# A change to a kernel

A Trainium2 kernel in raw Bass. Each change is traced through the code before it is run; then its result is given, and at the end why.

## The inputs

From the reference program:

~~~python
kernel_name = 'mk_seq_postln_d1_jaxref_r8_8ce2a7'
~~~

The reference program's inputs, by name, type and shape:

~~~text
L0_attn_x: float32 [8, 256, 256]
L0_attn_Wq1: float32 [256, 256]
L0_attn_Wq2: float32 [256, 256]
L0_attn_Wk: float32 [256, 256]
L0_attn_Wv: float32 [256, 256]
L0_attn_Wlam: float32 [256, 16]
L0_attn_Wo: float32 [256, 256]
L0_ffn_router_weight: float32 [8, 256]
L0_ffn_sh_gate: float32 [1024, 256]
L0_ffn_sh_up: float32 [1024, 256]
L0_ffn_sh_down: float32 [256, 1024]
L0_ffn_r_gate: float32 [128, 256]
L0_ffn_r_up: float32 [128, 256]
L0_ffn_r_down: float32 [256, 128]
~~~

## The kernel

This version passes the check below. Parts that the changes do not touch are left out, as marked.

~~~python
from contextlib import ExitStack
import concourse.bass as bass
from concourse import mybir
P = 128
B, T, D = 8, 256, 256
HEADS = 16
HEAD_DIM = D // HEADS
QHEADS = 2 * HEADS
INTER, MOE_INTER, ROUTED = 1024, 128, 8
TT = T // P
DK = D // P
FF_UNITS = (INTER + MOE_INTER) // P
SHARED_UNITS = INTER // P
QK_BLOCKS = 3 * D // P
Q_BLOCKS = 2 * D // P
QK_JOBS = QK_BLOCKS // 2
BLOCK_HEADS = P // HEAD_DIM
PROJ_COLS = 4 * D + HEADS
Q_PARTS = (0, 0, 0, 1, 1, 2)
K_PARTS = (0, 1, 2, 0, 1, 0)
SLOTS = len(Q_PARTS)
K_RUNS = ((5, 1), (3, 2), (0, 3))
STACK_LOADS = SLOTS + len(K_RUNS)
STACK_ROWS = SLOTS * HEAD_DIM
MAX_PARTS = 2
GROUPS = 8
CONSTS = 5
ROUTER_STEPS = 5
NEWTON = 3
NORM_STATS_STEPS = 2 * TT + 3
LN_STEPS = NORM_STATS_STEPS + (TT + 1) * NEWTON
V_COLS = 32
RING = 3
S_UNITS = QHEADS // 4 + QHEADS // 2
T_UNITS = 3 * GROUPS
DOWN_CHUNKS = 4
QK_AT, SHARED_AT, X1T_AT, ROUTER_AT, ROUTED_AT = (5, 9, 20), (2, 7, 11, 14), 12, 16, 18
FF_LAST_MAX, FF_MAX, FF_SCORES, FF_Y0, FF_Y1, FF_YT = range(0, 1), range(1, 5), range(5, 6), range(6, 7), range(7, 8), range(8, 9)
SPLIT_AT = 3
PROJ_CHUNKS = QK_JOBS + 1
W_PROJ = PROJ_CHUNKS
W_OUT = W_PROJ + 1
W_ROUTER = W_OUT + 1
SCALE = float(HEAD_DIM) ** -0.5
NEG = -3.0e38
EPS = 1e-5
RSQRT_SEED = float(0x5F3759DF - 0x400000)
# ... lines 48 to 51 left out
ALU = mybir.AluOpType
ACT = mybir.ActivationFunctionType
AX_X = mybir.AxisListType.X
def build_layer(nc, x, xT, w_proj, w_out, w_gu, w_down, w_router, out):
    with ExitStack() as ctx:
        def sb(name, shape, dt=F32):
            return ctx.enter_context(nc.sbuf_tensor(name, shape, dt))
        def sem(name):
            return ctx.enter_context(nc.semaphore(name))
        scratch = nc.dram_tensor("qk_parts_dram", [3, HEAD_DIM, BLOCK_HEADS, QK_BLOCKS, T], BF16, kind="Internal").ap()
# ... lines 62 to 65 left out
        wr_hi, wr_lo = sb("wr_hi", [P, DK, P], F32R), sb("wr_lo", [P, DK, P], F32R)
        ident = sb("ident", [P, P])
# ... lines 68 to 89 left out
        x1T_hi, x1T_lo = sb("x1T_hi", [P, DK, T], F32R), sb("x1T_lo", [P, DK, T], F32R)
# ... lines 91 to 97 left out
        logitT = sb("logitT", [ROUTED, T])
        top8 = sb("top8", [P, TT, 8])
        comb = sb("comb", [P, 6, TT])
        z2 = sb("z2", [P, TT, D])
# ... lines 102 to 107 left out
        GU_PIECES = ((1, slice(0, gu_cols), prob_flat[:, DK * PROJ_COLS:DK * PROJ_COLS + gu_cols]),
# ... lines 109 to 111 left out
        DOWN_PIECES = ((slice(0, FF_UNITS - RING), wd_raw[:, :, :]), (slice(FF_UNITS - RING, FF_UNITS), gate_t[:, :, :]))
        W_GATE_UP = len(GU_PIECES)
        W_DOWN = W_GATE_UP + len(DOWN_PIECES)
        def proj_chunk(c):
            return slice(c * 2 * P, (c + 1) * 2 * P if c < QK_JOBS else PROJ_COLS)
        ring = [ctx.enter_context(nc.psum_tensor(f"ring{k}", [P, 512], F32)) for k in range(RING)]
        ybank = [ctx.enter_context(nc.psum_tensor(f"ybank{k}", [P, 512], F32)) for k in range(2)]
        misc = ctx.enter_context(nc.psum_tensor("misc", [P, 512], F32))
        ff = [ctx.enter_context(nc.psum_tensor(f"ff{k}", [P, 512], F32)) for k in range(2)]
# ... lines 121 to 141 left out
        gu_full, gate_th_done, gate_done, h_done, h_hi_done, h_lo_done = (sem(n) for n in ("gu_full", "gate_th_done", "gate_done", "h_done", "h_hi_done", "h_lo_done"))
        logitT_full, logitT_done, logit_full, top_done, top_exp_done = (sem(n) for n in ("logitT_full", "logitT_done", "logit_full", "top_done", "top_exp_done"))
        shared_full, routed_full, z2_shared_done, z2_done, out_done = (sem(n) for n in ("shared_full", "routed_full", "z2_shared_done", "z2_done", "out_done"))
        router_step, norm2_step = sem("router_step"), sem("norm2_step")
        ATTN_STEPS = 1 + 3 * TT + LN_STEPS
        def is_first(b):
            return isinstance(b, int) and b == 0
        def qk_bank(b, n):
            return misc if is_first(b) and n == QK_JOBS - 1 else ybank[(n + 1) % 2]
        def own_wait(eng):
            eng.sem_inc(wait_passed, 1)
        block = ctx.enter_context(nc.Block())
        @block.sync
        def _(sp):
# ... lines 156 to 161 left out
            def store_part(b, n, p):
                sp.wait_ge((qk_h_done, qk_m_done, qk_l_done)[p], b * QK_JOBS + n + 1)
                sp.dma_start(scratch[p].rearrange("d r b t -> r d b t")[:, :, 2 * n:2 * n + 2, :],
                             parts[:, p, 2 * n:2 * n + 2, :]).then_inc(parts_stored[p], 16)
            def store_parts(b, jobs):
                for n in jobs:
                    for p in range(3):
                        store_part(b, n, p)
# ... lines 170 to 178 left out
            def load_max(b):
                for p, made in enumerate((max_h_done, max_l_done)):
                    sp.wait_ge(made, b + 1)
                    sp.dma_start(q_stack[STACK_ROWS + p:STACK_ROWS + p + 1, :, :, :], max_parts[:, p, :]).then_inc(max_loaded, 16)
# ... lines 183 to 187 left out
            def store_out(b):
                sp.wait_ge(out_done, (b + 1) * TT)
                own_wait(sp)
                sp.dma_start(out[b].rearrange("(t p) d -> p t d", p=P), out_t[:, :, :]).then_inc(out_stored, 16)
            def iteration(i, has_next=True, has_last=True):
                if has_next and not is_first(i):
                    load_xt(i + 1)
                load_x(i)
                if has_next:
                    store_parts(i + 1, range(QK_JOBS - 1))
                load_max(i)
                if has_next:
                    store_parts(i + 1, range(QK_JOBS - 1, QK_JOBS))
                if is_first(i):
                    for n, (units, raw) in enumerate(DOWN_PIECES):
                        sp.dma_start(raw, w_down.rearrange("(n p) d -> p n d", p=P)[:, units, :]).then_inc(wd_loaded[n], 16)
                if has_last:
                    store_out(i - 2)
                if has_next:
                    sp.wait_ge(t_full, (i + 1) * T_UNITS)
                    for p in range(3):
                        load_stacks(i + 1, p)
# ... lines 210 to 216 left out
            sp.wait_ge(consts_made, 1)
            sp.dma_start(wr_raw[:, :, 0:ROUTED], w_router.rearrange("(k p) n -> p k n", p=P)).then_inc(wr_loaded, 16)
            for n, p in ((0, 0), (1, 0), (0, 1), (2, 0), (1, 1), (2, 1), (0, 2), (1, 2), (2, 2)):
                store_part(0, n, p)
# ... lines 221 to 234 left out
        def _(pool):
            pool.memset(z2[:, :, :], 0.0).then_inc(consts_made, 1)
            pool.wait_ge(consts_made, 1)
            pool.memset(k_stack[STACK_ROWS:STACK_ROWS + MAX_PARTS, :, :, :], 1.0).then_inc(const_step, 1)
            pool.wait_ge(const_step, 1)
            pool.memset(ident[:, :], 0.0).then_inc(const_step, 1)
            pool.memset(ident_b[:, :], 0.0).then_inc(const_step, 1)
            pool.memset(mask_b[:, :], 0.0).then_inc(const_step, 1)
# ... lines 243 to 247 left out
            pool.affine_select(out=mask_b[:, :], in_=mask_b[:, :], compare_op=ALU.is_ge, fill=NEG, base=0,
                               pattern=[[-1, P]], channel_multiplier=1).then_inc(consts_made, 1)
            pool.memset(v_ones[:, :, :, HEAD_DIM:HEAD_DIM + 1], 1.0).then_inc(consts_made, 1)
            def third_parts(b):
                if not is_first(b):
                    pool.wait_ge(parts_stored[2], b * (16 * QK_JOBS))
                for n in range(QK_JOBS):
                    pool.wait_ge(qk_m_done, b * QK_JOBS + n + 1)
                    view = "p (b t) -> p b t"
                    pool.tensor_tensor(parts[:, 2, 2 * n:2 * n + 2, :], rest[:, n, :].rearrange(view, b=2),
                                       parts[:, 1, 2 * n:2 * n + 2, :], ALU.subtract).then_inc(qk_l_done, 1)
            def split_weight(n, lo, raw, hi):
                pool.wait_ge(mlp_w_hi_done, n)
                pool.tensor_tensor(lo, raw, hi.bitcast(F32), ALU.subtract).then_inc(mlp_w_lo_done, 1)
            def h_rests(b, units):
                for n in units:
                    pool.wait_ge(h_hi_done, b * FF_UNITS + n + 1)
                    pool.tensor_tensor(h_lo[:, n, :], h_full[:, n % RING, :], h_hi[:, n, :].bitcast(F32),
                                       ALU.subtract).then_inc(h_lo_done, 1)
            def causal(b, groups):
                for g in groups:
                    first = prob[:, g % RING, 0:2, :].rearrange("p x (h q) -> p (x h) q", h=2)[:, :, 0:P]
                    last = prob[:, g % RING, 2, :].rearrange("p (h q) -> p h q", q=P)
                    for units, v in ((2, first), (3, last)):
                        pool.wait_ge(exp_done, b * T_UNITS + 3 * g + units)
                        own_wait(pool)
                        pool.affine_select(out=v, in_=v, compare_op=ALU.is_ge, fill=0.0, base=0,
                                           pattern=[[0, 4], [1, P]], channel_multiplier=-1).then_inc(causal_done, 1)
            def iteration(i, has_next, has_prev):
                if is_first(i):
                    for n, (k, cols, raw) in enumerate(GU_PIECES):
                        split_weight(n + 1, wg_lo[:, k, cols], raw, wg_hi[:, k, cols])
                if has_next:
                    third_parts(i + 1)
                last = FF_MAX[-1]
                if has_prev:
                    h_rests(i - 1, range(last))
                causal(i, range(0, 1))
                if has_prev:
                    h_rests(i - 1, range(last, last + 1))
                causal(i, range(1, GROUPS))
                if has_prev:
                    h_rests(i - 1, range(last + 1, FF_UNITS))
                if is_first(i):
                    for n, (units, raw) in enumerate(DOWN_PIECES):
                        split_weight(W_GATE_UP + n + 1, wd_lo[:, units, :], raw, wd_hi[:, units, :])
# ... lines 294 to 301 left out
        def _(act):
            def copy(o, i):
                return nc.scalar.activation(o, i, ACT.Copy)
            def split_xt(b):
                act.wait_ge(xt_loaded, (b + 1) * 16)
                copy(xt_hi[:, :, :], xt_raw[:, :, :]).then_inc(xt_hi_done, 1)
            def first_part(b, n):
                act.wait_ge(qk_full, b * QK_JOBS + n + 1)
                copy(parts[:, 0, 2 * n:2 * n + 2, :], qk_bank(b, n)[:, :].rearrange("p (b t) -> p b t", b=2)).then_inc(qk_h_done, 1)
            def second_part(b, n):
                act.wait_ge(qk_rest_done, b * QK_JOBS + n + 1)
                copy(parts[:, 1, 2 * n:2 * n + 2, :], rest[:, n, :].rearrange("p (b t) -> p b t", b=2)).then_inc(qk_m_done, 1)
            def values(b, t):
                act.wait_ge(v_full, b * TT + t + 1)
                copy(v_ones[:, t, :, 0:HEAD_DIM], ring[1 + t][:, 0:D].rearrange("p (h d) -> p h d", h=HEADS)).then_inc(v_copied, 1)
                act.activation(lam_th[:, t, :], ring[1 + t][:, D:D + HEADS], ACT.Tanh, scale=0.5).then_inc(v_done, 1)
            def max_first(b):
                act.wait_ge(maxT_full, b + 1)
                if not is_first(b):
                    act.wait_ge(max_loaded, b * (16 * MAX_PARTS))
                copy(max_parts[:, 0, :], misc[0:QHEADS, 0:T]).then_inc(max_h_done, 1)
            def exps(b, g, units=range(3)):
                for u in units:
                    act.wait_ge(t_full, b * T_UNITS + 3 * g + u + 1)
                    if u == 0 and g >= RING:
                        act.wait_ge(pv_full, b * GROUPS + g - RING + 1)
                    act.activation(prob[:, g % RING, u, :], ring[u][:, :], ACT.Exp, scale=SCALE).then_inc(exp_done, 1)
            def gate_tanh(b, n):
                act.wait_ge(gu_full, b * FF_UNITS + n + 1)
                if is_first(b) and n == 0:
                    act.wait_ge(mlp_w_lo_done, W_DOWN)
                if n >= RING:
                    act.wait_ge(h_done, b * FF_UNITS + n - RING + 1)
                act.activation(gate_t[:, n % RING, :], ff[n % 2][:, 0:T], ACT.Tanh, scale=0.5).then_inc(gate_th_done, 1)
            def h_first(b, n):
                act.wait_ge(h_done, b * FF_UNITS + n + 1)
                copy(h_hi[:, n, :], h_full[:, n % RING, :]).then_inc(h_hi_done, 1)
            def gate_tanhs(b, units):
                for n in units:
                    gate_tanh(b, n)
            def mlp_units(b, units):
                for n in units:
                    gate_tanh(b, n)
                    if n > 0:
                        h_first(b, n - 1)
            def yT_first(b):
                act.wait_ge(yT_full, b + 1)
                copy(yT_hi[:, :, :], misc[:, :].rearrange("p (k t) -> p k t", k=DK)).then_inc(yT_hi_done, 1)
            def residual(b):
                act.wait_ge(x1_done, (b + 1) * TT)
                if not is_first(b):
                    act.wait_ge(out_done, b * TT)
                copy(z2[:, :, :], x1[:, :, :]).then_inc(residual_done, 1)
            def x1T_first(b):
                act.wait_ge(x1T_full, b + 1)
                copy(x1T_hi[:, :, :], misc[:, :].rearrange("p (k t) -> p k t", k=DK)).then_inc(x1T_hi_done, 1)
            def router(b):
                act.wait_ge(logitT_full, b + 1)
                copy(logitT[:, :], ff[0][0:ROUTED, 0:T]).then_inc(logitT_done, 1)
            def router_exp(b):
                act.wait_ge(router_step, b * ROUTER_STEPS + 1)
                act.activation(comb[:, 1, :], comb[:, 0, :], ACT.Exp).then_inc(top_exp_done, 1)
            def iteration(i, has_next=True, has_prev=True):
                if has_next:
                    split_xt(i + 1)
                    for p in range(2):
                        act.wait_ge(parts_stored[p], (i + 1) * (16 * QK_JOBS))
                for u in range(S_UNITS):
                    if is_first(i) and u == QK_AT[0] + 3:
                        for n, (k, cols, raw) in enumerate(GU_PIECES):
                            split_weight(wg_hi[:, k, cols], raw, wg_loaded[n], mlp_w_hi_done)
                    if has_next:
                        if u in QK_AT:
                            first_part(i + 1, QK_AT.index(u))
                        if u - 2 in QK_AT[:-1]:
                            second_part(i + 1, QK_AT.index(u - 2))
                    if has_prev:
                        if u == X1T_AT:
                            x1T_first(i - 1)
                        if u == ROUTER_AT:
                            router(i - 1)
                max_first(i)
                if has_prev:
                    mlp_units(i - 1, FF_LAST_MAX)
                    router_exp(i - 1)
                if has_next:
                    second_part(i + 1, QK_JOBS - 1)
                if has_prev:
                    mlp_units(i - 1, FF_MAX)
                if is_first(i):
                    act.wait_ge(mlp_w_lo_done, 1)
                exps(i, 0)
                if has_prev:
                    h_first(i - 1, FF_MAX[-1])
                exps(i, 1)
                if has_prev:
                    gate_tanhs(i - 1, FF_SCORES)
                for g in range(2, GROUPS):
                    exps(i, g)
                if is_first(i):
                    for n, (units, raw) in enumerate(DOWN_PIECES):
                        split_weight(wd_hi[:, units, :], raw, wd_loaded[n], mlp_w_hi_done)
                if has_prev:
                    residual(i - 1)
                    mlp_units(i - 1, FF_Y0)
                    mlp_units(i - 1, FF_Y1)
                yT_first(i)
                if has_prev:
                    mlp_units(i - 1, FF_YT)
                if has_next:
                    for t in range(TT):
                        values(i + 1, t)
                if has_prev:
                    h_first(i - 1, FF_UNITS - 1)
            def split_weight(hi, raw, loaded, done=w_hi_done):
                act.wait_ge(loaded, 16)
                copy(hi, raw).then_inc(done, 1)
            split_xt(0)
            for c in range(QK_JOBS):
# ... lines 421 to 436 left out
                iteration(i)
            iteration(B - 1, has_next=False)
            x1T_first(B - 1)
            router(B - 1)
            mlp_units(B - 1, range(1))
            router_exp(B - 1)
            mlp_units(B - 1, range(1, FF_UNITS))
# ... lines 444 to 446 left out
        def _(pe):
            def product(o, lhs_hi, lhs_lo, rhs_hi, rhs_lo, first, last):
                pe.matmul(o, lhs_lo, rhs_hi, start=first, stop=False)
                pe.matmul(o, lhs_hi, rhs_lo, start=False, stop=False)
                return pe.matmul(o, lhs_hi, rhs_hi, start=False, stop=last)
            def qk_job(b, n):
                if n == 0:
                    pe.wait_ge(xt_hi_done, b + 1)
                    pe.wait_ge(xt_lo_done, b + 1)
                if is_first(b):
                    pe.wait_ge(w_hi_done, n + 1)
                    pe.wait_ge(w_lo_done, n + 1)
                elif n == QK_JOBS - 1:
                    pe.wait_ge(qk_rest_done, b * QK_JOBS + 1)
                elif not isinstance(b, int) or b > 1:
                    if n == 0:
                        pe.wait_ge(y2_done, (b - 1) * TT)
                    else:
                        pe.wait_ge(z1_done, b - 1)
                for h in range(2):
                    f = slice((2 * n + h) * P, (2 * n + h + 1) * P)
                    for k in range(DK):
                        mm = product(qk_bank(b, n)[:, h * T:(h + 1) * T], wp_hi[:, k, f], wp_lo[:, k, f],
                                     xt_hi[:, k, :], xt_lo[:, k, :], k == 0, k == DK - 1)
                mm.then_inc(qk_full, 1)
            def v_job(b, t):
                q = slice(t * P, (t + 1) * P)
                w = slice(3 * D, PROJ_COLS)
                for k in range(DK):
                    mm = product(ring[1 + t][:, 0:D + HEADS], xt_hi[:, k, q], xt_lo[:, k, q], wp_hi[:, k, w], wp_lo[:, k, w],
                                 k == 0, k == DK - 1)
                mm.then_inc(v_full, 1)
            def k_head(rows, h, tokens):
                return k_stack[rows, h % BLOCK_HEADS, h // BLOCK_HEADS, tokens]
            def q_head(rows, h, tokens):
                return q_stack[rows, h % BLOCK_HEADS, h // BLOCK_HEADS, tokens]
            def q_pair(rows, n, tokens):
                h = 2 * n
                return q_stack[rows, h % BLOCK_HEADS:h % BLOCK_HEADS + 2, h // BLOCK_HEADS, tokens]
# ... lines 486 to 550 left out
            def y_jobs(b, t):
                for k, (done, full) in enumerate(((y1_done, y1_full), (y2_done, y2_full))):
                    if t == 0:
                        pe.wait_ge(yv_done, b * GROUPS + (k + 1) * (GROUPS // 2))
                        pe.wait_ge(yv_done, b * GROUPS + GROUPS - 1 + k)
                    else:
                        pe.wait_ge(done, b * TT + t)
                    for j in range(4):
                        mm = pe.transpose(ybank[k][:, j * P:(j + 1) * P], yv[:, 4 * k + j, t * P:(t + 1) * P], ident[:, :])
                    mm.then_inc(full, 1)
            def yT_job(b):
                pe.wait_ge(max_l_done, b + 1)
                for t in range(TT):
                    pe.wait_ge(y_done, b * TT + t + 1)
                    for k in range(DK):
                        mm = pe.transpose(misc[:, k * T + t * P:k * T + (t + 1) * P], y1[:, t, k * P:(k + 1) * P], ident[:, :])
                mm.then_inc(yT_full, 1)
            def wo_job(b):
                pe.wait_ge(yT_hi_done, b + 1)
                pe.wait_ge(yT_lo_done, b + 1)
                pe.wait_ge(y1_done, (b + 1) * TT)
                if is_first(b):
                    pe.wait_ge(w_hi_done, W_OUT)
                    pe.wait_ge(w_lo_done, W_OUT)
                for t in range(TT):
                    q = slice(t * P, (t + 1) * P)
                    for k in range(DK):
                        mm = product(ybank[0][:, t * D:(t + 1) * D], yT_hi[:, k, q], yT_lo[:, k, q], wo_hi[:, k, :], wo_lo[:, k, :],
                                     k == 0, k == DK - 1)
                mm.then_inc(wo_full, 1)
            def x1T_job(b):
                pe.wait_ge(yT_lo_done, b + 1)
                for t in range(TT):
                    pe.wait_ge(x1_done, b * TT + t + 1)
                    for k in range(DK):
                        mm = pe.transpose(misc[:, k * T + t * P:k * T + (t + 1) * P], x1[:, t, k * P:(k + 1) * P], ident[:, :])
                mm.then_inc(x1T_full, 1)
            def gu_units(b, units):
                for n in units:
                    if n == 0:
                        pe.wait_ge(x1T_hi_done, b + 1)
                        pe.wait_ge(x1T_lo_done, b + 1)
                        pe.wait_ge(logitT_done, b + 1)
                        pe.wait_ge(z2_done, (b + 1) * TT)
                    if n == 1:
                        pe.wait_ge(top_done, (b + 1) * TT)
                    if is_first(b) and n == 0:
                        pe.wait_ge(mlp_w_lo_done, W_GATE_UP)
                    if n > 1:
                        pe.wait_ge(h_done, b * FF_UNITS + n - 1)
                    for j in range(2):
                        f = slice((2 * n + j) * P, (2 * n + j + 1) * P)
                        for k in range(DK):
                            mm = product(ff[n % 2][:, j * T:(j + 1) * T], wg_hi[:, k, f], wg_lo[:, k, f], x1T_hi[:, k, :], x1T_lo[:, k, :],
                                         k == 0, k == DK - 1)
                    mm.then_inc(gu_full, 1)
            def router_job(b):
                pe.wait_ge(x1T_hi_done, b + 1)
                pe.wait_ge(x1T_lo_done, b + 1)
                if not is_first(b):
                    pe.wait_ge(h_done, b * FF_UNITS)
                else:
                    pe.wait_ge(w_hi_done, W_ROUTER)
                    pe.wait_ge(w_lo_done, W_ROUTER)
                for k in range(DK):
                    mm = product(ff[0][:, 0:T], wr_hi[:, k, :], wr_lo[:, k, :], x1T_hi[:, k, :], x1T_lo[:, k, :], k == 0, k == DK - 1)
                mm.then_inc(logitT_full, 1)
            def logit_job(b):
                if not is_first(b):
                    pe.wait_ge(z2_shared_done, b)
                pe.wait_ge(logitT_done, b + 1)
                own_wait(pe)
                for t in range(TT):
                    mm = pe.transpose(ff[1][:, t * ROUTED:(t + 1) * ROUTED], logitT[:, t * P:(t + 1) * P], ident[0:ROUTED, 0:ROUTED])
                mm.then_inc(logit_full, 1)
            def down(bank, t, units, first, last):
                for n in units:
                    q = slice(t * P, (t + 1) * P)
                    mm = product(bank[:, t * D:(t + 1) * D], h_hi[:, n, q], h_lo[:, n, q], wd_hi[:, n, :], wd_lo[:, n, :],
                                 n == first, n == last)
                return mm
            def shared_chunk(b, c):
                half = SHARED_UNITS * TT // DOWN_CHUNKS
                t, n = divmod(c * half, SHARED_UNITS)
                if c == 0:
                    pe.wait_ge(h_lo_done, (b + 1) * FF_UNITS)
                mm = down(ff[1], t, range(n, n + half), 0, SHARED_UNITS - 1)
                if c == DOWN_CHUNKS - 1:
                    mm.then_inc(shared_full, 1)
            def routed_job(b, last=False):
                if last:
                    pe.wait_ge(h_done, (b + 1) * FF_UNITS)
                else:
                    pe.wait_ge(logitT_done, b + 2)
                for t in range(TT):
                    mm = down(ff[0], t, range(SHARED_UNITS, FF_UNITS), SHARED_UNITS, FF_UNITS - 1)
                mm.then_inc(routed_full, 1)
            def iteration(i, has_next=True, has_prev=True, has_last=True):
                pe.wait_ge(stack_loaded, (i + 1) * (16 * STACK_LOADS))
                for u in range(S_UNITS):
                    s_unit(i, u)
                    if has_next and u in QK_AT:
                        qk_job(i + 1, QK_AT.index(u))
                    if has_last and u in SHARED_AT:
                        shared_chunk(i - 2, SHARED_AT.index(u))
                    if has_prev and u == X1T_AT:
                        x1T_job(i - 1)
                    if has_prev and u == ROUTER_AT:
                        router_job(i - 1)
                    if has_last and u == ROUTED_AT:
                        routed_job(i - 2)
                if has_prev:
                    gu_units(i - 1, FF_LAST_MAX)
                    logit_job(i - 1)
                max_job(i, has_prev)
                if has_prev:
                    gu_units(i - 1, FF_MAX)
                pe.wait_ge(max_loaded, (i + 1) * (16 * MAX_PARTS))
                for g in range(GROUPS + 2):
                    if g < GROUPS:
                        t_group(i, g)
                    if g == 0 and has_prev:
                        gu_units(i - 1, FF_SCORES)
                    if g >= 2:
                        pv_group(i, g - 2, has_next)
                y_jobs(i, 0)
                if has_prev:
                    gu_units(i - 1, FF_Y0)
                y_jobs(i, 1)
                if has_prev:
                    gu_units(i - 1, FF_Y1)
                yT_job(i)
                if has_prev:
                    gu_units(i - 1, FF_YT)
                if has_next:
                    for t in range(TT):
                        v_job(i + 1, t)
                wo_job(i)
            for n in range(QK_JOBS):
                qk_job(0, n)
# ... lines 691 to 698 left out
            with pe.Fori(2, B - 1) as i:
                iteration(i)
            iteration(B - 1, has_next=False)
            for c in range(DOWN_CHUNKS):
                shared_chunk(B - 2, c)
            x1T_job(B - 1)
            router_job(B - 1)
            routed_job(B - 2)
            gu_units(B - 1, FF_LAST_MAX)
            logit_job(B - 1)
            gu_units(B - 1, range(1, FF_UNITS))
            for c in range(DOWN_CHUNKS):
                shared_chunk(B - 1, c)
            routed_job(B - 1, last=True)
        @block.vector
        def _(dve):
            def stepper(semaphore, done):
                count = [done]
                def step(ins):
                    count[0] = count[0] + 1
                    ins.then_inc(semaphore, 1)
                def settle():
                    dve.wait_ge(semaphore, count[0])
                return step, settle
            def norm_stats(which, z, step, settle):
                stats, mv = ln_stats[:, which], ln_mv[:, which]
                half_var, r, seed = ln_t[:, which, 0, :], ln_t[:, which, 1, :], ln_i[:, which, :]
                for t in range(TT):
                    step(dve.bn_stats(stats[:, t, :], z[:, t, :]))
                settle()
                own_wait(dve)
                for t in range(TT):
                    step(dve.bn_aggr(mv[:, t, :], stats[:, t, :]))
                settle()
                step(dve.tensor_scalar(half_var, mv[:, :, 1], EPS, 0.5, ALU.add, ALU.mult))
                settle()
                step(dve.tensor_scalar(seed, half_var.bitcast(I32), 1, None, ALU.logical_shift_right))
                settle()
                step(dve.tensor_scalar(r.bitcast(I32), seed, -1.0, RSQRT_SEED, ALU.mult, ALU.add))
            def norm_newton(which, step, settle):
                half_var, r, a = ln_t[:, which, 0, :], ln_t[:, which, 1, :], ln_t[:, which, 2, :]
                settle()
                for t in range(TT):
                    step(dve.scalar_tensor_tensor(a[:, t:t + 1], r[:, t:t + 1], r[:, t:t + 1], half_var[:, t:t + 1], ALU.mult, ALU.mult))
                settle()
                step(dve.scalar_tensor_tensor(r, a, 1.5, r, ALU.subtract, ALU.mult, reverse0=True))
            def norm_apply(which, z, y, y_sem, step, settle):
                settle()
                for t in range(TT):
                    dve.tensor_scalar(y[:, t, :], z[:, t, :], ln_mv[:, which, t, 0:1], ln_t[:, which, 1, t:t + 1], ALU.subtract,
                                      ALU.mult).then_inc(y_sem, 1)
            def split_xt(b):
                dve.wait_ge(xt_hi_done, b + 1)
                dve.tensor_tensor(xt_lo[:, :, :], xt_raw[:, :, :], xt_hi[:, :, :].bitcast(F32), ALU.subtract).then_inc(xt_lo_done, 1)
            def qk_rest(b, n):
                dve.wait_ge(qk_h_done, b * QK_JOBS + n + 1)
                dve.tensor_tensor(rest[:, n, :].rearrange("p (b t) -> p b t", b=2), qk_bank(b, n)[:, :].rearrange("p (b t) -> p b t", b=2),
                                  parts[:, 0, 2 * n:2 * n + 2, :], ALU.subtract).then_inc(qk_rest_done, 1)
# ... lines 757 to 765 left out
            def max_second(b):
                dve.wait_ge(max_h_done, b + 1)
                dve.tensor_tensor(max_parts[:, 1, :], misc[0:QHEADS, 0:T], max_parts[:, 0, :], ALU.subtract).then_inc(max_l_done, 1)
            def mlp_unit(b, n):
                dve.wait_ge(gate_th_done, b * FF_UNITS + n + 1)
                dve.scalar_tensor_tensor(gate_t[:, n % RING, :], gate_t[:, n % RING, :], 1.0, ff[n % 2][:, 0:T], ALU.add,
                                         ALU.mult).then_inc(gate_done, 1)
                dve.wait_ge(gate_done, b * FF_UNITS + n + 1)
                if n >= RING:
                    dve.wait_ge(h_lo_done, b * FF_UNITS + n - RING + 1)
                dve.scalar_tensor_tensor(h_full[:, n % RING, :], gate_t[:, n % RING, :], 0.5, ff[n % 2][:, T:2 * T], ALU.mult,
                                         ALU.mult).then_inc(h_done, 1)
            def evacuate_pv(b, g):
                dve.wait_ge(pv_full, b * GROUPS + g + 1)
                dve.tensor_copy(yv[:, g, :], ybank[g % 2][:, 0:T]).then_inc(yv_done, 1)
            def normalize_y(b, t, step, settle):
                def heads(bank):
                    return bank[:, :].rearrange("p (h c) -> p h c", c=V_COLS)
                def wide(r):
                    return r.unsqueeze(2).to_broadcast([P, HEADS, HEAD_DIM])
# ... lines 786 to 792 left out
                dve.tensor_tensor(y1[:, t, :].rearrange(view, h=HEADS), heads(ybank[0])[:, :, 0:HEAD_DIM], wide(recip[:, 0, :]),
                                  ALU.mult).then_inc(y1_done, 1)
                settle()
                dve.tensor_tensor(y2[:, t, :].rearrange(view, h=HEADS), heads(ybank[1])[:, :, 0:HEAD_DIM], wide(recip[:, 2, :]),
                                  ALU.mult).then_inc(y2_done, 1)
                dve.wait_ge(y1_done, b * TT + t + 1)
                dve.wait_ge(y2_done, b * TT + t + 1)
                dve.tensor_tensor(y1[:, t, :], y1[:, t, :], y2[:, t, :], ALU.subtract).then_inc(y_done, 1)
            def yT_second(b):
                dve.wait_ge(yT_hi_done, b + 1)
                dve.tensor_tensor(yT_lo[:, :, :], misc[:, :].rearrange("p (k t) -> p k t", k=DK), yT_hi[:, :, :].bitcast(F32),
                                  ALU.subtract).then_inc(yT_lo_done, 1)
            def add_input(b):
                dve.wait_ge(wo_full, b + 1)
                dve.wait_ge(x_loaded, (b + 1) * 16)
                dve.tensor_tensor(z1[:, :, :], ybank[0][:, :].rearrange("p (t d) -> p t d", t=TT), x_in[:, :, :], ALU.add).then_inc(z1_done, 1)
                dve.wait_ge(z1_done, b + 1)
            def x1T_second(b):
                dve.wait_ge(x1T_hi_done, b + 1)
                dve.tensor_tensor(x1T_lo[:, :, :], misc[:, :].rearrange("p (k t) -> p k t", k=DK), x1T_hi[:, :, :].bitcast(F32),
                                  ALU.subtract).then_inc(x1T_lo_done, 1)
            def router_top(b, step):
                dve.wait_ge(logit_full, b + 1)
                own_wait(dve)
                for t in range(TT):
                    dve.max(top8[:, t, :], ff[1][:, t * ROUTED:(t + 1) * ROUTED]).then_inc(top_done, 1)
                dve.wait_ge(top_done, (b + 1) * TT)
                step(dve.tensor_tensor(comb[:, 0, :], top8[:, :, 1], top8[:, :, 0], ALU.subtract))
            def router_sum(b, step, settle):
                dve.wait_ge(top_exp_done, b + 1)
                step(dve.tensor_scalar(comb[:, 2, :], comb[:, 1, :], 1.0, None, ALU.add))
                settle()
                step(dve.reciprocal(comb[:, 3, :], comb[:, 2, :]))
                settle()
                step(dve.tensor_tensor(comb[:, 4, :], comb[:, 1, :], comb[:, 3, :], ALU.mult))
                settle()
                step(dve.tensor_tensor(comb[:, 5, :], comb[:, 3, :], comb[:, 4, :], ALU.add))
            def add_shared(b):
                dve.wait_ge(shared_full, b + 1)
                dve.wait_ge(residual_done, b + 1)
                dve.tensor_tensor(z2[:, :, :], ff[1][:, :].rearrange("p (t d) -> p t d", t=TT), z2[:, :, :], ALU.add).then_inc(z2_shared_done, 1)
            def add_routed(b):
                dve.wait_ge(routed_full, b + 1)
                dve.wait_ge(z2_shared_done, b + 1)
                dve.wait_ge(router_step, (b + 1) * ROUTER_STEPS)
                for t in range(TT):
                    dve.scalar_tensor_tensor(z2[:, t, :], ff[0][:, t * D:(t + 1) * D], comb[:, 5, t:t + 1], z2[:, t, :], ALU.mult,
                                             ALU.add).then_inc(z2_done, 1)
                dve.wait_ge(z2_done, (b + 2) * TT)
            def second_norm_end(b, step, settle):
                if not is_first(b):
                    dve.wait_ge(out_stored, (b + 1) * 16)
                norm_apply(1, z2, out_t, out_done, step, settle)
            def iteration(i, has_next=True, has_prev=True, has_last=True):
# ... lines 847 to 849 left out
                if has_next:
                    dve.wait_ge(qk_l_done, (i + 1) * QK_JOBS)
                if has_prev:
                    before = stepper(attn_step, i * ATTN_STEPS - LN_STEPS + NORM_STATS_STEPS)
# ... lines 854 to 877 left out
                if has_prev:
                    for n in FF_LAST_MAX:
                        mlp_unit(i - 1, n)
                if has_next:
                    qk_rest(i + 1, QK_JOBS - 1)
                if has_prev:
                    router_sum(i - 1, *router_steps)
                    for n in FF_MAX:
                        mlp_unit(i - 1, n)
                    for n in FF_SCORES:
                        mlp_unit(i - 1, n)
                for g in range(GROUPS):
                    if g == 0 and is_first(i):
                        dve.wait_ge(mlp_w_lo_done, W_GATE_UP)
                    evacuate_pv(i, g)
# ... lines 893 to 913 left out
            def split_weight(n, lo, raw, hi):
                dve.wait_ge(w_hi_done, n)
                dve.tensor_tensor(lo, raw, hi.bitcast(F32), ALU.subtract).then_inc(w_lo_done, 1)
# ... lines 917 to 928 left out
            with dve.Fori(2, B - 1) as i:
                iteration(i)
            iteration(B - 1, has_next=False)
            def last_norm(b):
                norm2 = stepper(norm2_step, b * LN_STEPS)
                norm_stats(1, z2, *norm2)
                for _ in range(NEWTON):
                    norm_newton(1, *norm2)
                second_norm_end(b, *norm2)
            first = stepper(attn_step, B * ATTN_STEPS - LN_STEPS + NORM_STATS_STEPS)
            for _ in range(NEWTON):
                norm_newton(0, *first)
            dve.wait_ge(residual_done, B - 1)
            norm_apply(0, z1, x1, x1_done, *first)
            add_shared(B - 2)
            x1T_second(B - 1)
            add_routed(B - 2)
            last_router = stepper(router_step, (B - 1) * ROUTER_STEPS)
            router_top(B - 1, last_router[0])
            mlp_unit(B - 1, 0)
            router_sum(B - 1, *last_router)
            for n in range(1, 4):
                mlp_unit(B - 1, n)
            last_norm(B - 2)
            for n in range(4, FF_UNITS):
                mlp_unit(B - 1, n)
            add_shared(B - 1)
            add_routed(B - 1)
            last_norm(B - 1)
_OUT = ((B, T, D), "float32")
def kernel(**inputs):
    import numpy as np
    import concourse.bacc as bacc
    from concourse.bass_utils import run_bass_kernel_spmd
    a = {n[len("L0_"):]: np.asarray(v) for n, v in inputs.items()}
    gate = np.concatenate([a["ffn_sh_gate"], a["ffn_r_gate"]]).reshape(FF_UNITS, 1, P, D)
    up = np.concatenate([a["ffn_sh_up"], a["ffn_r_up"]]).reshape(FF_UNITS, 1, P, D)
    arrays = {
        "x": a["attn_x"],
        "xT": a["attn_x"].transpose(0, 2, 1),
        "w_proj": np.concatenate([a["attn_Wq1"], a["attn_Wq2"], a["attn_Wk"], a["attn_Wv"], a["attn_Wlam"]], axis=1),
        "w_out": a["attn_Wo"],
        "w_gu": np.concatenate([gate, up], axis=1).reshape(2 * FF_UNITS * P, D).T,
        "w_down": np.concatenate([a["ffn_sh_down"], a["ffn_r_down"]], axis=1).T,
        "w_router": a["ffn_router_weight"].T,
    }
    arrays = {n: np.ascontiguousarray(v) for n, v in arrays.items()}
    nc = bacc.Bacc("TRN2", target_bir_lowering=False, num_devices=1)
    args = {n: nc.dram_tensor(n, v.shape, mybir.dt.from_np(v.dtype), kind="ExternalInput").ap() for n, v in arrays.items()}
    out = nc.dram_tensor("out", _OUT[0], F32, kind="ExternalOutput").ap()
    build_layer(nc, out=out, **args)
    return run_bass_kernel_spmd(nc, [arrays], core_ids=[0]).results[0]["out"]
~~~

## The check

Each version is built for the chip and then run in the instruction-level simulator with its race detector on. The run must end, and the outputs must be finite and agree with the reference within bounds. A version can fail by a data race, a semaphore race, a deadlock, NaN or inf, wrong values, a read of memory that it has not written, or a refusal by the build. The simulator fills memory that was never written with NaN and refuses most reads of bytes that still belong to an earlier tile. The race detector takes semaphore waits and drains, with what follows from them, as order. Queue order serves between TensorE's matmuls and transposes, except in the row-tile case below; on another engine it does not order a compute instruction's write after an earlier compute instruction's read, whatever the distance. It also counts as data races, when nothing orders them, two engines on one PSUM bank and 32-partition quadrant, reads included; two matmuls from different row tiles of one tiling mode into one bank and quadrant; and two Pool instructions in which different Q7 cores both read or both write the same 16 partitions, the cores being counted from each operand's start partition. A wait on an engine's compute instruction covers its earlier compute instructions. Most reads of SBUF or PSUM bytes last written under another tensor's name are refused, padding included.

## Change 1, to the kernel above

~~~diff
--- before.py
+++ after.py
@@ -34,9 +34,9 @@
 S_UNITS = QHEADS // 4 + QHEADS // 2
 T_UNITS = 3 * GROUPS
 DOWN_CHUNKS = 4
-QK_AT, SHARED_AT, X1T_AT, ROUTER_AT, ROUTED_AT = (5, 9, 20), (2, 7, 11, 14), 12, 16, 18
+QK_AT, SHARED_AT, X1T_AT, ROUTER_AT, ROUTED_AT = (9, 14, 20), (0, 2, 4, 7), 11, 16, 18
 FF_LAST_MAX, FF_MAX, FF_SCORES, FF_Y0, FF_Y1, FF_YT = range(0, 1), range(1, 5), range(5, 6), range(6, 7), range(7, 8), range(8, 9)
-SPLIT_AT = 3
+SPLIT_AT, QK_REST_AT = 5, 2
 PROJ_CHUNKS = QK_JOBS + 1
 W_PROJ = PROJ_CHUNKS
 W_OUT = W_PROJ + 1
@@ -355,9 +355,9 @@
             def x1T_first(b):
                 act.wait_ge(x1T_full, b + 1)
                 copy(x1T_hi[:, :, :], misc[:, :].rearrange("p (k t) -> p k t", k=DK)).then_inc(x1T_hi_done, 1)
-            def router(b):
+            def router(b, bank=ff[0]):
                 act.wait_ge(logitT_full, b + 1)
-                copy(logitT[:, :], ff[0][0:ROUTED, 0:T]).then_inc(logitT_done, 1)
+                copy(logitT[:, :], bank[0:ROUTED, 0:T]).then_inc(logitT_done, 1)
             def router_exp(b):
                 act.wait_ge(router_step, b * ROUTER_STEPS + 1)
                 act.activation(comb[:, 1, :], comb[:, 0, :], ACT.Exp).then_inc(top_exp_done, 1)
@@ -384,10 +384,9 @@
                 if has_prev:
                     mlp_units(i - 1, FF_LAST_MAX)
                     router_exp(i - 1)
+                    mlp_units(i - 1, FF_MAX)
                 if has_next:
                     second_part(i + 1, QK_JOBS - 1)
-                if has_prev:
-                    mlp_units(i - 1, FF_MAX)
                 if is_first(i):
                     act.wait_ge(mlp_w_lo_done, 1)
                 exps(i, 0)
@@ -405,12 +404,13 @@
                     residual(i - 1)
                     mlp_units(i - 1, FF_Y0)
                     mlp_units(i - 1, FF_Y1)
+                if has_next:
+                    values(i + 1, 0)
                 yT_first(i)
                 if has_prev:
                     mlp_units(i - 1, FF_YT)
                 if has_next:
-                    for t in range(TT):
-                        values(i + 1, t)
+                    values(i + 1, 1)
                 if has_prev:
                     h_first(i - 1, FF_UNITS - 1)
             def split_weight(hi, raw, loaded, done=w_hi_done):
@@ -437,7 +437,7 @@
                 iteration(i)
             iteration(B - 1, has_next=False)
             x1T_first(B - 1)
-            router(B - 1)
+            router(B - 1, ybank[1])
             mlp_units(B - 1, range(1))
             router_exp(B - 1)
             mlp_units(B - 1, range(1, FF_UNITS))
@@ -604,7 +604,7 @@
                             mm = product(ff[n % 2][:, j * T:(j + 1) * T], wg_hi[:, k, f], wg_lo[:, k, f], x1T_hi[:, k, :], x1T_lo[:, k, :],
                                          k == 0, k == DK - 1)
                     mm.then_inc(gu_full, 1)
-            def router_job(b):
+            def router_job(b, bank=ff[0]):
                 pe.wait_ge(x1T_hi_done, b + 1)
                 pe.wait_ge(x1T_lo_done, b + 1)
                 if not is_first(b):
@@ -613,15 +613,15 @@
                     pe.wait_ge(w_hi_done, W_ROUTER)
                     pe.wait_ge(w_lo_done, W_ROUTER)
                 for k in range(DK):
-                    mm = product(ff[0][:, 0:T], wr_hi[:, k, :], wr_lo[:, k, :], x1T_hi[:, k, :], x1T_lo[:, k, :], k == 0, k == DK - 1)
+                    mm = product(bank[:, 0:T], wr_hi[:, k, :], wr_lo[:, k, :], x1T_hi[:, k, :], x1T_lo[:, k, :], k == 0, k == DK - 1)
                 mm.then_inc(logitT_full, 1)
-            def logit_job(b):
+            def logit_job(b, bank=ff[1]):
                 if not is_first(b):
                     pe.wait_ge(z2_shared_done, b)
                 pe.wait_ge(logitT_done, b + 1)
                 own_wait(pe)
                 for t in range(TT):
-                    mm = pe.transpose(ff[1][:, t * ROUTED:(t + 1) * ROUTED], logitT[:, t * P:(t + 1) * P], ident[0:ROUTED, 0:ROUTED])
+                    mm = pe.transpose(bank[:, t * ROUTED:(t + 1) * ROUTED], logitT[:, t * P:(t + 1) * P], ident[0:ROUTED, 0:ROUTED])
                 mm.then_inc(logit_full, 1)
             def down(bank, t, units, first, last):
                 for n in units:
@@ -629,21 +629,23 @@
                     mm = product(bank[:, t * D:(t + 1) * D], h_hi[:, n, q], h_lo[:, n, q], wd_hi[:, n, :], wd_lo[:, n, :],
                                  n == first, n == last)
                 return mm
-            def shared_chunk(b, c):
+            def shared_chunk(b, c, bank=ff[1]):
                 half = SHARED_UNITS * TT // DOWN_CHUNKS
                 t, n = divmod(c * half, SHARED_UNITS)
-                if c == 0:
+                if bank is ff[1] and c == 0:
                     pe.wait_ge(h_lo_done, (b + 1) * FF_UNITS)
-                mm = down(ff[1], t, range(n, n + half), 0, SHARED_UNITS - 1)
+                elif bank is not ff[1]:
+                    pe.wait_ge(h_lo_done, b * FF_UNITS + n + half)
+                mm = down(bank, t, range(n, n + half), 0, SHARED_UNITS - 1)
                 if c == DOWN_CHUNKS - 1:
                     mm.then_inc(shared_full, 1)
-            def routed_job(b, last=False):
-                if last:
-                    pe.wait_ge(h_done, (b + 1) * FF_UNITS)
+            def routed_job(b, bank=ff[0]):
+                if bank is ff[0]:
+                    pe.wait_ge(logitT_done, b + 2)
                 else:
-                    pe.wait_ge(logitT_done, b + 2)
-                for t in range(TT):
-                    mm = down(ff[0], t, range(SHARED_UNITS, FF_UNITS), SHARED_UNITS, FF_UNITS - 1)
+                    pe.wait_ge(h_lo_done, (b + 1) * FF_UNITS)
+                for t in range(TT):
+                    mm = down(bank, t, range(SHARED_UNITS, FF_UNITS), SHARED_UNITS, FF_UNITS - 1)
                 mm.then_inc(routed_full, 1)
             def iteration(i, has_next=True, has_prev=True, has_last=True):
                 pe.wait_ge(stack_loaded, (i + 1) * (16 * STACK_LOADS))
@@ -679,12 +681,13 @@
                 y_jobs(i, 1)
                 if has_prev:
                     gu_units(i - 1, FF_Y1)
+                if has_next:
+                    v_job(i + 1, 0)
                 yT_job(i)
                 if has_prev:
                     gu_units(i - 1, FF_YT)
                 if has_next:
-                    for t in range(TT):
-                        v_job(i + 1, t)
+                    v_job(i + 1, 1)
                 wo_job(i)
             for n in range(QK_JOBS):
                 qk_job(0, n)
@@ -699,17 +702,22 @@
             with pe.Fori(2, B - 1) as i:
                 iteration(i)
             iteration(B - 1, has_next=False)
-            for c in range(DOWN_CHUNKS):
+            for c in range(DOWN_CHUNKS - 1):
                 shared_chunk(B - 2, c)
+            routed_job(B - 2, ring[1])
             x1T_job(B - 1)
-            router_job(B - 1)
-            routed_job(B - 2)
-            gu_units(B - 1, FF_LAST_MAX)
-            logit_job(B - 1)
-            gu_units(B - 1, range(1, FF_UNITS))
-            for c in range(DOWN_CHUNKS):
-                shared_chunk(B - 1, c)
-            routed_job(B - 1, last=True)
+            shared_chunk(B - 2, DOWN_CHUNKS - 1)
+            router_job(B - 1, ybank[1])
+            gu_units(B - 1, range(0, 1))
+            logit_job(B - 1, ybank[0])
+            gu_units(B - 1, range(1, 7))
+            shared_chunk(B - 1, 0, ring[0])
+            gu_units(B - 1, range(7, 8))
+            shared_chunk(B - 1, 2, ring[0])
+            gu_units(B - 1, range(8, 9))
+            shared_chunk(B - 1, 1, ring[0])
+            shared_chunk(B - 1, 3, ring[0])
+            routed_job(B - 1, ring[2])
         @block.vector
         def _(dve):
             def stepper(semaphore, done):
@@ -811,11 +819,11 @@
                 dve.wait_ge(x1T_hi_done, b + 1)
                 dve.tensor_tensor(x1T_lo[:, :, :], misc[:, :].rearrange("p (k t) -> p k t", k=DK), x1T_hi[:, :, :].bitcast(F32),
                                   ALU.subtract).then_inc(x1T_lo_done, 1)
-            def router_top(b, step):
+            def router_top(b, step, bank=ff[1]):
                 dve.wait_ge(logit_full, b + 1)
                 own_wait(dve)
                 for t in range(TT):
-                    dve.max(top8[:, t, :], ff[1][:, t * ROUTED:(t + 1) * ROUTED]).then_inc(top_done, 1)
+                    dve.max(top8[:, t, :], bank[:, t * ROUTED:(t + 1) * ROUTED]).then_inc(top_done, 1)
                 dve.wait_ge(top_done, (b + 1) * TT)
                 step(dve.tensor_tensor(comb[:, 0, :], top8[:, :, 1], top8[:, :, 0], ALU.subtract))
             def router_sum(b, step, settle):
@@ -827,16 +835,16 @@
                 step(dve.tensor_tensor(comb[:, 4, :], comb[:, 1, :], comb[:, 3, :], ALU.mult))
                 settle()
                 step(dve.tensor_tensor(comb[:, 5, :], comb[:, 3, :], comb[:, 4, :], ALU.add))
-            def add_shared(b):
+            def add_shared(b, bank=ff[1]):
                 dve.wait_ge(shared_full, b + 1)
                 dve.wait_ge(residual_done, b + 1)
-                dve.tensor_tensor(z2[:, :, :], ff[1][:, :].rearrange("p (t d) -> p t d", t=TT), z2[:, :, :], ALU.add).then_inc(z2_shared_done, 1)
-            def add_routed(b):
+                dve.tensor_tensor(z2[:, :, :], bank[:, :].rearrange("p (t d) -> p t d", t=TT), z2[:, :, :], ALU.add).then_inc(z2_shared_done, 1)
+            def add_routed(b, bank=ff[0]):
                 dve.wait_ge(routed_full, b + 1)
                 dve.wait_ge(z2_shared_done, b + 1)
                 dve.wait_ge(router_step, (b + 1) * ROUTER_STEPS)
                 for t in range(TT):
-                    dve.scalar_tensor_tensor(z2[:, t, :], ff[0][:, t * D:(t + 1) * D], comb[:, 5, t:t + 1], z2[:, t, :], ALU.mult,
+                    dve.scalar_tensor_tensor(z2[:, t, :], bank[:, t * D:(t + 1) * D], comb[:, 5, t:t + 1], z2[:, t, :], ALU.mult,
                                              ALU.add).then_inc(z2_done, 1)
                 dve.wait_ge(z2_done, (b + 2) * TT)
             def second_norm_end(b, step, settle):
@@ -878,14 +886,15 @@
                 if has_prev:
                     for n in FF_LAST_MAX:
                         mlp_unit(i - 1, n)
-                if has_next:
-                    qk_rest(i + 1, QK_JOBS - 1)
-                if has_prev:
                     router_sum(i - 1, *router_steps)
                     for n in FF_MAX:
                         mlp_unit(i - 1, n)
+                        if has_next and n == QK_REST_AT:
+                            qk_rest(i + 1, QK_JOBS - 1)
                     for n in FF_SCORES:
                         mlp_unit(i - 1, n)
+                elif has_next:
+                    qk_rest(i + 1, QK_JOBS - 1)
                 for g in range(GROUPS):
                     if g == 0 and is_first(i):
                         dve.wait_ge(mlp_w_lo_done, W_GATE_UP)
@@ -929,32 +938,34 @@
             with dve.Fori(2, B - 1) as i:
                 iteration(i)
             iteration(B - 1, has_next=False)
-            def last_norm(b):
-                norm2 = stepper(norm2_step, b * LN_STEPS)
-                norm_stats(1, z2, *norm2)
-                for _ in range(NEWTON):
-                    norm_newton(1, *norm2)
-                second_norm_end(b, *norm2)
             first = stepper(attn_step, B * ATTN_STEPS - LN_STEPS + NORM_STATS_STEPS)
             for _ in range(NEWTON):
                 norm_newton(0, *first)
             dve.wait_ge(residual_done, B - 1)
             norm_apply(0, z1, x1, x1_done, *first)
+            x1T_second(B - 1)
             add_shared(B - 2)
-            x1T_second(B - 1)
-            add_routed(B - 2)
+            add_routed(B - 2, ring[1])
             last_router = stepper(router_step, (B - 1) * ROUTER_STEPS)
-            router_top(B - 1, last_router[0])
-            mlp_unit(B - 1, 0)
-            router_sum(B - 1, *last_router)
-            for n in range(1, 4):
+            router_top(B - 1, last_router[0], ybank[0])
+            norm2 = stepper(norm2_step, (B - 2) * LN_STEPS)
+            for n in range(FF_UNITS):
                 mlp_unit(B - 1, n)
-            last_norm(B - 2)
-            for n in range(4, FF_UNITS):
-                mlp_unit(B - 1, n)
-            add_shared(B - 1)
-            add_routed(B - 1)
-            last_norm(B - 1)
+                if n == 0:
+                    router_sum(B - 1, *last_router)
+                if n == 1:
+                    norm_stats(1, z2, *norm2)
+                if 1 < n < NEWTON + 2:
+                    norm_newton(1, *norm2)
+                if n == NEWTON + 2:
+                    second_norm_end(B - 2, *norm2)
+            add_shared(B - 1, ring[0])
+            add_routed(B - 1, ring[2])
+            norm2 = stepper(norm2_step, (B - 1) * LN_STEPS)
+            norm_stats(1, z2, *norm2)
+            for _ in range(NEWTON):
+                norm_newton(1, *norm2)
+            second_norm_end(B - 1, *norm2)
 _OUT = ((B, T, D), "float32")
 def kernel(**inputs):
     import numpy as np
~~~

### Trace

1. Hunks in order.
   - Constants: QK_AT becomes (9, 14, 20), SHARED_AT (0, 2, 4, 7), X1T_AT 11; SPLIT_AT is 5, and QK_REST_AT = 2 is new.
   - ACT `router` takes a bank.
   - ACT `iteration`: `mlp_units(i - 1, FF_MAX)` now precedes `second_part(i + 1, QK_JOBS - 1)` (gate_t, h_hi, parts; h_done, qk_m_done).
   - ACT: `values(i + 1, 0)` moves before `yT_first` (ring[1], v_ones, lam_th).
   - ACT tail: the router reads ybank[1].
   - PE `router_job`, `logit_job`, `shared_chunk` and `routed_job` take banks; in the last two the waits depend on the bank.
   - PE `iteration`: `v_job(i + 1, 0)` moves before `yT_job`.
   - PE tail: ring[0..2] and ybank[0..1] are used; shared chunks of batch 7 run in the order 0, 2, 1, 3.
   - DVE `router_top`, `add_shared` and `add_routed` take banks.
   - DVE `iteration`: `qk_rest(i + 1, 2)` moves from before `router_sum` to after `mlp_unit(i - 1, 2)`.
   - DVE tail: units of batch 7 are interleaved with the norm of batch 6.

2. Schedule constants in the PE loop. Shared chunk 0 at u=0 waits `h_lo_done, (b + 1) * FF_UNITS` with b = i-2, which follows all nine h writes of that batch, and these read both ff banks. Starting at u=0 instead of u=2 leaves that wait in place. Chunks 0, 1, 2, 3 still run in that order there. Parts of `s_unit` and of the DVE placement around SPLIT_AT are left out, so nothing is claimed about them.

3. Q/K jobs. Job 2 for b>0 uses ybank[1], as job 0 does, and waits `qk_rest_done, b * QK_JOBS + 1`. At u=14 job 1 writes ybank[0]; at u=20 job 2 follows the read of job 0. ACT `first_part` positions use the same QK_AT, and `second_part` for jobs 0 and 1 comes at u = 11 and 16, both below S_UNITS = 24. The indices fit.

4. Early `v_job(i + 1, 0)`. Could it overwrite lam_th[:, 0] while batch i needs it? It follows `y_jobs(i, 1)`, where `pe.wait_ge(done, b * TT + t)` requires y1_done and y2_done at 2i+1, so token tile 0 has been normalised. The exact lam_th read lies in left-out lines; the printed part shows no fault. ACT then waits v_full at 2(i+1)+1, which the job supplies before `yT_job`, so the order on the two engines agrees.

5. ACT and DVE reorder, with i=2, so b=1 for the feed-forward and b=3 for Q/K. ACT after `max_first(2)`: unit 0, `router_exp(1)`, units 1 to 4, then `second_part(3, 2)`. DVE: unit 0, `router_sum`, units 1 and 2, `qk_rest(3, 2)`, units 3, 4, 5. Does `qk_rest` get its input? It needs qk_h_done 12, from `first_part(3, 2)` at u=20, earlier on ACT. It passes and raises qk_rest_done to 12.

6. DVE unit 3 of batch 1. The line `if n >= RING:` with RING = 3 applies: `dve.wait_ge(h_lo_done, b * FF_UNITS + n - RING + 1)` is 9+1 = 10. Batch 0 supplied 9. The tenth increment comes only from Pool `h_rests(1, ...)` with n=0.

7. Pool in iteration 2. Its printed body is `if has_next: third_parts(i + 1)`, and only after it `h_rests(i - 1, range(last))`. `third_parts(3)` waits for qk_m_done at 10, 11 and 12 in turn. Values 10 and 11 come from `second_part(3, 0)` and `second_part(3, 1)` inside the S loop. Value 12 comes from `second_part(3, 2)`, since `QK_AT[:-1]` excludes job 2 from the loop. Pool therefore stands before `h_rests` until ACT reaches the moved call.

8. Can ACT reach it? `mlp_units(1, range(1, 5))` runs as follows.
   - n=1: tanh, then `h_first(0)` waits h_done 10.
   - n=2: tanh, then `h_first(1)` waits 11.
   - n=3: tanh waits h_done 10, then `h_first(2)` waits 12. DVE units 0 to 2 supply these; they have no h_lo_done wait.
   - n=4: tanh waits h_done 11, then `h_first(3)` runs `act.wait_ge(h_done, b * FF_UNITS + n + 1)` = 13.

   h_done 13 is the final increment of DVE unit 3, which stands at h_lo_done 10.

9. The cycle is closed: DVE unit 3 waits for Pool's `h_rests` n=0; Pool waits for qk_m_done 12; ACT's `second_part(3, 2)` stands behind `h_first(1, 3)`; that waits for h_done 13 from DVE unit 3. Each engine's instruction stream meets its waits in program order, so no later instruction supplies one. Before the change, `qk_rest` and `second_part` both came before units 1 to 4, which broke this chain. The Pool side is untouched by the diff.

10. Does it occur with other i? In iteration 0 has_prev is false, and DVE takes `elif has_next`, so it passes. The first iteration with both flags set meets the cycle; the i=1 call is in left-out lines, while `Fori(2, B - 1)` uses the default flags and certainly has both. The counts scale with b, so no leftover increment helps.

11. Tail, PE. half = 8*2/4 = 4, so chunk 0 is (t=0, n=0..3), chunk 2 is (t=1, n=0..3), and chunk 1 is (t=0, n=4..7), all in ring[0]. Chunk 2 begins with `start=True` on n=0. The Trainium skill's PSUM page says that such a matmul clears the written bits over the whole 2 KiB bank in the quadrants written. Columns 0:256 lose their bits, and chunk 1, with start=False, overwrites the partial sum of units 0..3. Batch 7 would lose half of its shared sum for tokens 0..127. This is a real second fault.

12. Tail, waits. `shared_chunk(7, 0, ring[0])` needs h_lo_done 63+4 and follows gu unit 6; DVE reaches unit 3 after the batch-6 norm steps. Chunk 2 has n=0, so it needs 67 too, and chunks 1 and 3 need 71, reachable after unit 8 is issued. `routed_job(B - 1, ring[2])` waits 72. No cycle shows there.

13. Weighing. The wrong sum of step 11 lies after the loop, in the last batch. The cycle of steps 6 to 9 is certain on every schedule and is met in the second or third iteration, long before the tail. The printed lines show no certain race before it. The forecast is a hang, with ACT at `h_first`, DVE at `h_lo_done` and Pool at `qk_m_done`.

Verdict before the run: it deadlocks (chance of passing: 2 in 100).

### Result

The version deadlocked.

~~~text
DeadlockException: Deadlock detected!
simulate(): machine quiescent with 56 timeline(s) still parked — deadlock:
  core 0 I-168: parked on SemWait { wait: SyncWait { sync_type: semaphore, id: 131, ant_name: Some("qk_m_done"), wait_mode: sem_ge_imm, wait_value: Some(9), wait_reg: None }, receive_overhead_ns: 0 }
  core 0 I-2035: parked on SemWait { wait: SyncWait { sync_type: semaphore, id: 165, ant_name: Some("h_done"), wait_mode: sem_ge_imm, wait_value: Some(4), wait_reg: None }, receive_overhead_ns: 29 }
~~~

## Trying a fix

Step 9 found this cycle, met already at i=1: qk_m_done 9 is Pool awaiting `second_part(2, 2)`, and h_done 4 is ACT's `h_first(0, 3)`. That split must follow unit 2, matching DVE. Step 11's cleared partial sum also needs chunk 1 before chunk 2.

~~~diff
--- before.py
+++ after.py
@@ -385,7 +385,9 @@
                     mlp_units(i - 1, FF_LAST_MAX)
                     router_exp(i - 1)
-                    mlp_units(i - 1, FF_MAX)
+                    mlp_units(i - 1, range(FF_MAX[0], QK_REST_AT + 1))
                 if has_next:
                     second_part(i + 1, QK_JOBS - 1)
+                if has_prev:
+                    mlp_units(i - 1, range(QK_REST_AT + 1, FF_MAX[-1] + 1))
                 if is_first(i):
                     act.wait_ge(mlp_w_lo_done, 1)
@@ -714,7 +716,7 @@
             shared_chunk(B - 1, 0, ring[0])
             gu_units(B - 1, range(7, 8))
-            shared_chunk(B - 1, 2, ring[0])
             gu_units(B - 1, range(8, 9))
             shared_chunk(B - 1, 1, ring[0])
+            shared_chunk(B - 1, 2, ring[0])
             shared_chunk(B - 1, 3, ring[0])
             routed_job(B - 1, ring[2])
~~~

ACT now needs only DVE units 0 to 2 and the following `qk_rest` before the split, so Pool can reach `h_rests` and release unit 3. Chunk 1 finishes the first token half before chunk 2 clears bits, and its wait for 71 follows unit 8's issue. The later `qk_rest` still reads ybank[1], which needs a likely left-out wait in `pv_group`; the new S-loop positions also rest on left-out DVE lines. Passing remains likelier than not. Chance of passing: 77 in 100.

The patched version passed the check.

The run confirms the two hunks together; neither was tested alone, and nothing was run on a chip. The patch cures both faults without extra order. It gives up chunk 2's place between units 7 and 8, and `second_part` behind all of `FF_MAX`. "is Pool awaiting" and "is ACT's" are readings: SP's `store_part(2, 2, 1)` and PE's unit 5 wait for the same values. The forecast guessed at a left-out wait in `pv_group`.

## Why change 1 failed

Each engine meets its own waits in program order, so a producer call must not stand behind work that needs what its consumer does only after waiting for that call. This comes from the code. Formerly ACT's `second_part` and DVE's `qk_rest` both preceded units 1 to 4. The Trainium skill's page on debugging hangs lists unsatisfiable semaphore waits as a cause, so a chip would hang too (not run).

The trace in hindsight. The forecast was right. Steps 6 to 9 decided it, and they hold. Recounted for i = 2, the waits are h_lo_done 10, qk_m_done 12 and h_done 13; for i = 1 the same formulas give 1, 9 and 4. Step 10 left i = 1 open because its call is not printed; the result settles that it already hangs there. Steps 2, 4 and 10 touched left-out lines and said so. One clause of step 12 is false: of the batch-6 norm in the tail, only `norm_stats` and the first `norm_newton` precede DVE's unit 3; the other two Newton steps and `second_norm_end` follow it. That changes no wait in the step. Step 11's second fault holds by the code and the PSUM page, but the failing run never reached it, so no run shows it. The patched version does not have it: chunks 0, 1, 2 and 3 follow in that order in ring[0].

To carry over. When a producer call is moved behind other work on one engine, list every engine that waits for it, and check that nothing queued behind that wait, such as a ring-slot release, is needed by the work now placed in front.
